# A change to a kernel

A Trainium2 kernel in raw Bass. Each change is traced through the code before it is run; then its result is given, and at the end why.

## The inputs

From the reference program:

~~~python
kernel_name = 'mk_decoder_postln_d2_seqx_r4_5a7e97'
~~~

The reference program's inputs, by name, type and shape:

~~~text
x: float32 [8, 256, 256]
ctx_1024: float32 [8, 256, 256]
L0_attn_in_proj: float32 [256, 64]
L0_attn_out_proj: float32 [64, 256]
L0_attn_frequencies: float32 [64]
L0_attn_decays: float32 [64]
L0_attn_ss_W: float32 [256, 256]
L0_attn_ss_b: float32 [256]
L0_attn_gate_W: float32 [256, 256]
L0_attn_gate_b: float32 [256]
L0_attn_fin_W: float32 [256, 256]
L0_attn_fin_b: float32 [256]
L0_xattn_Wq: float32 [256, 256]
L0_xattn_Wk: float32 [256, 256]
L0_xattn_Wv: float32 [256, 256]
L0_xattn_Wo: float32 [256, 256]
L0_ffn_w_up: float32 [8, 1024, 256]
L0_ffn_w_down: float32 [8, 256, 1024]
L0_ffn_b_up: float32 [8, 1024]
L0_ffn_b_down: float32 [8, 256]
L0_ffn_w_router: float32 [8, 256]
L1_attn_w_qkv: float32 [256, 768]
L1_xattn_Wq: float32 [256, 256]
L1_xattn_bq: float32 [256]
L1_xattn_Wk: float32 [256, 256]
L1_xattn_bk: float32 [256]
L1_xattn_Wv: float32 [256, 256]
L1_xattn_bv: float32 [256]
L1_xattn_Wo: float32 [256, 256]
L1_xattn_bo: float32 [256]
L1_ffn_rw1: float32 [256, 256]
L1_ffn_rb1: float32 [256]
L1_ffn_rw2: float32 [256, 8]
L1_ffn_rb2: float32 [8]
L1_ffn_we1: float32 [8, 256, 1024]
L1_ffn_be1: float32 [8, 1024]
L1_ffn_we2: float32 [8, 1024, 256]
L1_ffn_be2: float32 [8, 256]
~~~

## The kernel

This version passes the check below. Parts that the changes do not touch are left out, as marked.

~~~python
from contextlib import ExitStack
import numpy as np
import concourse.bass as bass
from concourse import mybir
F32 = mybir.dt.float32
BF16 = mybir.dt.bfloat16
I32 = mybir.dt.int32
U32 = mybir.dt.uint32
ALU = mybir.AluOpType
ACT = mybir.ActivationFunctionType
AX = mybir.AxisListType
P = 128
B, S, D = 8, 256, 256
N = B * S
NT = N // P
QT = S // P
KC = D // P
NH, DK = 16, 16
HP = NH // 2
# ... lines 20 to 22 left out
E, U, TOPK = 8, 1024, 2
UC = U // P
# ... lines 25 to 28 left out
STEP = 16
class Core:
    def __init__(self, nc, stack):
        self.nc = nc
        self.stack = stack
# ... lines 34 to 39 left out
    def sb(self, name, shape, dtype=F32):
        return self.stack.enter_context(self.nc.sbuf_tensor(name, shape, dtype))
    def ps(self, name, shape=(P, 512), dtype=F32):
        return self.stack.enter_context(self.nc.psum_tensor(name, list(shape), dtype))
    def sem(self, name):
        self.sems.append(self.nc.alloc_semaphore(name))
        return self.sems[-1]
def fold(ap, n):
    return ap.rearrange("p (n c) -> p n c", n=n)
def spread(ap, n, axis):
    shape = list(ap.shape)
    shape.insert(axis, n)
    return ap.unsqueeze(axis).broadcast_to(shape)
def batch_of(x_all, i):
    step = QT * D // STEP
    return x_all[:, bass.ds(i * step, QT * D)]
# ... lines 56 to 58 left out
def wait_reuse(engine, sem, value):
    if not (isinstance(value, int) and value <= 0):
        engine.wait_ge(sem, value)
def each_batch(engine, body, last=(B - 1) * STEP):
    body(0)
    with engine.Fori(STEP, last + 1, STEP) as i:
        body(i)
class Norm:
# ... lines 67 to 72 left out
        self.summed = core.sem(f"{tag}_summed")
# ... lines 74 to 77 left out
        self.done = core.sem(f"{tag}_done")
        self.carrier = core.sem(f"{tag}_norm_carrier")
    def vector_moments(self, nc, dve, i):
        dve.wait_ge(self.summed, i + STEP)
        for qt in range(QT):
# ... lines 83 to 86 left out
        for qt in range(QT):
            last = nc.vector.bn_aggr(self.moments[:, qt, :], self.stats[:, qt, :])
        last.then_inc(self.moments_ready, STEP)
    def pool_rstd(self, nc, pool, i, minus_half):
        pool.wait_ge(self.moments_ready, i + STEP)
        nc.gpsimd.tensor_scalar(self.var[:, :], self.moments[:, :, 1], EPS, None, ALU.add)\
            .then_inc(self.var_ready, STEP)
        pool.wait_ge(self.var_ready, i + STEP)
        nc.gpsimd.tensor_tensor(self.rstd[:, :], self.var[:, :], minus_half[:, 0:QT], ALU.pow)\
            .then_inc(self.rstd_ready, STEP)
    def vector_scale(self, nc, dve, i, x_all, batch=None):
        dve.wait_ge(self.rstd_ready, i + STEP)
        for qt in range(QT):
            last = nc.vector.tensor_scalar(tile_of(x_all, i if batch is None else batch, qt),
                                           self.y[:, qt, :], self.moments[:, qt, 0:1],
                                           self.rstd[:, qt:qt + 1],
                                           ALU.subtract, ALU.mult)
        last.then_inc(self.done, STEP)
def kernel_spectrum(nc, a, g, mx):
    with ExitStack() as stack:
        core = Core(nc, stack)
# ... lines 108 to 122 left out
        const = core.sb("const", [P, 4 * P + 3 + NH // KC])
# ... lines 124 to 126 left out
        loaded = core.sem("p0_loaded")
# ... lines 128 to 133 left out
        with nc.Block() as block:
            @block.sync
            def _(sp):
                sp.dma_start(mode[:, 0:1], a["decays"]).then_inc(loaded, 16)
                sp.dma_start(mode[:, 1:2], a["frequencies"]).then_inc(loaded, 16)
                sp.dma_start(lag[:, :], a["lag"]).then_inc(loaded, 16)
                sp.dma_start(w_in[:, :], a["in_projT"]).then_inc(loaded, 16)
                sp.dma_start(w_out[:, :], a["out_proj"]).then_inc(loaded, 16)
                mx.load_transforms(sp, a)
                mx.load_weights(sp, a)
# ... lines 144 to 162 left out
            def _(dve):
# ... lines 164 to 191 left out
                nc.vector.tensor_tensor(modes[:, :], wave[:, :], decay_env[:, :], ALU.mult).then_inc(v, 1)
                dve.wait_ge(spec_done, 1)
                half = KC * D
                nc.vector.tensor_copy(mx.spec_re[:, :], re_ps[:, 0:half])
                nc.vector.tensor_copy(mx.spec_re2[:, :], re_ps[:, 0:half])
                nc.vector.tensor_copy(mx.spec_im[:, :], im_ps[:, 0:half]).then_inc(v, 1)
# ... lines 198 to 215 left out
            def _(pool):
                nc.gpsimd.memset(g.minus_half[:, :], -0.5)
                nc.gpsimd.memset(g.minus_one[:, :], -1.0)
                nc.gpsimd.memset(g.ones16[:, :], 1.0)
                nc.gpsimd.memset(g.ones_row[:, :], 1.0)
                pool.wait_ge(g.const_loaded, 16)
                nc.gpsimd.tensor_copy(g.ident[:, :], const[:, 0:P])
                nc.gpsimd.tensor_copy(g.ident16[:, :], const[:, 0:P])
                nc.gpsimd.tensor_copy(g.before16[:, :], const[:, P:2 * P])
                for h in range(2):
                    nc.gpsimd.tensor_copy(g.causal16[:, h, :], const[:, 2 * P:3 * P])
                nc.gpsimd.tensor_copy(g.pair_mask[:, :], const[:, 3 * P:3 * P + 2])
# ... lines 228 to 233 stand in the diff
        xb = core.sb("m_xb", [P, QT, D])
        xT = core.sb("m_xT", [P, KC, S])
        prod = core.sb("m_prod", [P, 4, KC * D])
        yf = core.sb("m_yf", [P, NF, D])
        yT = core.sb("m_yT", [P, KC, S])
        ssT = core.sb("m_ssT", [P, KC, S])
        gateT = core.sb("m_gateT", [P, KC, S])
        mixT = core.sb("m_mixT", [P, KC, S])
        xr = core.sb("m_xr", [P, QT, D])
        norm = Norm(core, "m")
        ps_xT, ps_re, ps_im, ps_gate, ps_y, ps_ss, ps_out = (core.ps(f"m_ps{n}") for n in range(7))
        xb_ready, xT_ps, xT_ready, u_ps, prod_ready, yf_ready = (
            core.sem(f"m_{n}") for n in ("xb_ready", "xT_ps", "xT_ready", "u_ps", "prod_ready", "yf_ready"))
        gate_ps, gate_ready, y_ps, yT_ready, ss_ps, ss_ready, mix_ready, out_ps, xr_ready = (
            core.sem(f"m_{n}") for n in ("gate_ps", "gate_ready", "y_ps", "yT_ready", "ss_ps", "ss_ready",
                                         "mix_ready", "out_ps", "xr_ready"))
        last_base = (B - 1) * STEP
        with nc.Block() as block:
            @block.sync
            def _(sp):
                load_later(sp)
            @block.gpsimd
            def _(pool):
# ... lines 257 to 263 left out
                def back(i):
                    wait_reuse(pool, norm.summed, i)
                    nc.gpsimd.tensor_tensor(xr[:, :, :], fold(batch_of(g.x_all, i), QT),
                                            spread(mx.fin_b[:, :], QT, 1), ALU.add).then_inc(xr_ready, STEP)
                pool.wait_ge(g.x_loaded, 16)
                pool.wait_ge(mx.loaded, mx.loads)
# ... lines 270 to 278 left out
            def _(pe):
                def front(j):
                    pe.wait_ge(xb_ready, j + STEP)
# ... lines 282 to 303 left out
                def inverse(i):
# ... lines 305 to 320 left out
                def project(i):
# ... lines 322 to 342 left out
            def _(act):
                def take(j):
                    act.wait_ge(xT_ps, j + STEP)
                    wait_reuse(act, gate_ps, j)
                    nc.scalar.activation(xT[:, :, :], fold(ps_xT[:, :], KC), ACT.Copy).then_inc(xT_ready, STEP)
# ... lines 348 to 376 left out
            def _(dve):
                def take(j):
                    wait_reuse(dve, u_ps, j)
                    nc.vector.tensor_copy(xb[:, :, :].rearrange("p t c -> p (t c)"), batch_of(g.x_all, j))\
                        .then_inc(xb_ready, STEP)
# ... lines 382 to 395 left out
                def back(i, following=None):
                    dve.wait_ge(out_ps, i + STEP)
                    dve.wait_ge(xr_ready, i + STEP)
                    wait_reuse(dve, norm.done, i)
                    nc.vector.tensor_tensor(norm.y[:, :, :], fold(ps_out[:, :], QT), xr[:, :, :], ALU.add)\
                        .then_inc(norm.summed, STEP)
# ... lines 402 to 406 left out
                dve.wait_ge(mx.loaded, mx.loads)
                take(0)
                spectrum(0)
                take(STEP)
                def batch(i):
                    spectrum(i + STEP)
                    mix(i)
                    back(i, i + 2 * STEP)
                each_batch(dve, batch, last_base - 2 * STEP)
                spectrum(last_base)
                mix(last_base - STEP)
# ... lines 418 to 423 stand in the diff
    HALF = UNITS // KC
    PAIRS = HP // KC
    GROUP = 1 if top else PAIRS
    PROBS = 2 if top else 4
    TURNED = 2 * GROUP
    LAG = 1 if top else 2
    AHEAD = 2 if top else 3
    def unit(u):
        u %= UNITS
        return u // HALF, u // PAIRS % QT, u % PAIRS
    def keys(qt):
        return qt + 1 if causal else QT
    with ExitStack() as stack:
        core = Core(nc, stack)
        xb = core.sb(f"{tag}_xb", [P, QT, D])
        xT = core.sb(f"{tag}_xT", [P, KC, S])
        cT = core.sb(f"{tag}_cT", [P, KC, S]) if cross else xT
        qT = core.sb(f"{tag}_qT", [P, KC, S])
        kz = core.sb(f"{tag}_kz", [P, KC, 2 if top else NH // KC, S])
        val = core.sb(f"{tag}_val", [P, QT, HP * 4 * DK])
# ... lines 444 to 449 left out
        inverse = core.sb(f"{tag}_inverse", [P, PROBS, 2])
        neg_max = core.sb(f"{tag}_neg_max", [P, 4, 2])
        ctxT = core.sb(f"{tag}_ctxT", [P, KC, S])
# ... lines 453 to 460 left out
        carrier = core.sem(f"{tag}_carrier")
        bq_ready = core.sem(f"{tag}_bq_ready")
        norm = Norm(core, tag)
# ... lines 464 to 466 left out
        j_bank = [core.ps(f"{tag}_j{n}") for n in range(2)]
        (xb_ready, cT_loaded, xT_ps, xT_ready, q_ready, qk_ps, k_ready, v_ps, v_ready, s_ps, s_read, max_ready,
         topk_ready, top_step, neg_ready, kept_ready, dropped_ready, subtracted, inverse_ready, p_ready, tp_ps,
         pt_ready, av_ps, ctx_ready, o_ps, residual_ready, val_zeroed, bk_ready) = (
            core.sem(f"{tag}_{n}") for n in (
# ... lines 472 to 475 left out
        last_base = (B - 1) * STEP
        def probT(u):
            if top:
                return turned_weights[:, u % TURNED, :, :, :]
            _, qt, j = unit(u)
# ... lines 481 to 483 left out
        def o_bank(m):
            return o_banks[m][:, 0:S] if len(o_banks) == KC else o_banks[0][:, m * S:(m + 1) * S]
        def batches(engine, body):
            body(0, 0, True, False)
            assert (B - 2) % AHEAD == 0
            with engine.Fori(STEP, last_base - AHEAD * STEP + 1, AHEAD * STEP) as i:
                for n in range(AHEAD):
                    body(i + n * STEP if n else i, (n + 1) % AHEAD, False, False)
            body(last_base, (B - 1) % AHEAD, False, True)
        with nc.Block() as block:
            @block.sync
            def _(sp):
                def load(j):
                    wait_reuse(sp, v_ps, j)
                    b_rows = KC * P // STEP
                    src = a["ctxT"][bass.ds(j * b_rows, KC * P), :]
                    sp.dma_start(cT[:, :, :], src.rearrange("(k p) s -> p k s", p=P)).then_inc(cT_loaded, 16)
# ... lines 501 to 506 left out
            def _(pool):
                def take(j):
                    wait_reuse(pool, xT_ps, j)
                    nc.gpsimd.tensor_copy(xb[:, :, :].rearrange("p t c -> p (t c)"), batch_of(g.x_all, j))\
                        .then_inc(xb_ready, STEP)
                def residual(i):
# ... lines 513 to 538 left out
                def body(i, n, first, last):
# ... lines 540 to 550 left out
            def _(pe):
                def turn_x(j):
                    pe.wait_ge(xb_ready, j + STEP)
                    wait_reuse(pe, v_ready, j)
                    for k in range(KC):
                        for t in range(QT):
                            last = nc.tensor.transpose(j_bank[1][:, k * S + t * P:k * S + (t + 1) * P],
                                                       xb[:, t, k * P:(k + 1) * P], g.ident[:, :])
                    last.then_inc(xT_ps, STEP)
# ... lines 560 to 575 left out
                def project_v(j, m, t):
# ... lines 577 to 588 left out
                def score(i, n, u):
                    m, qt, j = unit(u)
# ... lines 591 to 595 left out
                    seen = keys(qt) * P
                    out = fold(s_bank(n, u)[:, :], 2)[:, :, 0:seen]
                    if top:
                        rows = slice(32 * j, 32 * j + 32)
                        moving = kz[rows, m, :, 0:seen]
                    else:
                        rows = slice(0, P)
# ... lines 603 to 700 left out
                def take_x(j):
                    act.wait_ge(xT_ps, j + STEP)
                    wait_reuse(act, v_ps, j)
                    nc.scalar.activation(xT[:, :, :], fold(j_bank[1][:, :], KC), ACT.Copy)\
                        .then_inc(xT_ready, STEP)
# ... lines 706 to 775 left out
                def context(i, m):
                    act.wait_ge(av_ps, i + (m + 1) * HALF)
                    if m == 0:
                        wait_reuse(act, o_ps, i)
                    nc.scalar.activation(ctxT[:, m, :], o_bank(m), ACT.Copy).then_inc(ctx_ready, HALF)
# ... lines 781 to 822 left out
                def maxima(i, n, u):
                    seen = keys(unit(u)[1]) * P
                    dve.wait_ge(s_ps, i + u + 1)
                    nc.vector.tensor_reduce(neg_max[:, u % 4, :], fold(s_bank(n, u)[:, :], 2)[:, :, 0:seen],
                                            AX.X, ALU.max, negate=True).then_inc(max_ready, 1)
# ... lines 828 to 859 left out
                def add(i):
                    dve.wait_ge(o_ps, i + STEP)
                    dve.wait_ge(residual_ready, i + STEP)
                    nc.vector.tensor_tensor(norm.y[:, :, :], fold(j_bank[0][:, :], QT), norm.y[:, :, :], ALU.add)\
                        .then_inc(norm.summed, STEP)
# ... lines 865 to 899 left out
        core = Core(nc, stack)
        xb = core.sb(f"{tag}_xb", [P, 2, QT, D])
        xT = core.sb(f"{tag}_xT", [P, 2, KC, S])
# ... lines 903 to 905 left out
        xb_ready, xT_ps, xT_ready, hid_ps, hid_ready, logit_ps, logit_ready, x_stored = (
            core.sem(f"{tag}_{n}") for n in ("xb_ready", "xT_ps", "xT_ready", "hid_ps", "hid_ready", "logit_ps",
                                             "logit_ready", "x_stored"))
        with nc.Block() as block:
            @block.sync
            def _(sp):
                w.load(sp)
                sp.dma_start(x_rows.rearrange("(t p) c -> p t c", p=P), fold(g.x_all[:, :], NT))\
                    .then_inc(x_stored, 16)
                sp.dma_start(r.bias_up[:, :], w.b_up.broadcast_to([P, E * U])).then_inc(r.bias_loaded, 16)
                sp.wait_ge(x_stored, 16)
# ... lines 917 to 988 left out
                def take(i, s):
                    wait_reuse(dve, xT_ps, i - STEP)
                    nc.vector.tensor_copy(xb[:, s, :, :].rearrange("p t c -> p (t c)"), batch_of(g.x_all, i))\
                        .then_inc(xb_ready, STEP)
# ... lines 993 to 1018 left out
        core = Core(nc, stack)
        top8 = core.sb(f"{tag}_top8", [P, NT, 8])
        index = core.sb(f"{tag}_index", [P, NT, 8], U32)
# ... lines 1022 to 1027 left out
        tiles = core.sb(f"{tag}_tiles", [P, 6, E])
# ... lines 1029 to 1033 left out
        at = core.sb(f"{tag}_at", [P, 3, TOPK * NT])
# ... lines 1035 to 1040 left out
        v, exp_ready, count_ps, hot_ready, placed_ready, token_ps = (
            core.sem(f"{tag}_{n}") for n in ("vector_step", "exp_ready", "count_ps", "hot_ready",
                                             "placed_ready", "token_ps"))
# ... lines 1044 to 1056 left out
            def _(act):
                act.wait_ge(v, 2)
                nc.scalar.activation(gap[:, 1, :], gap[:, 0, :], ACT.Exp).then_inc(exp_ready, 1)
# ... lines 1060 to 1156 left out
def expert_phase(nc, g, tag, r, b_down, x_rows, ys, func):
    with ExitStack() as stack:
        core = Core(nc, stack)
        xg = core.sb(f"{tag}_xg", [P, D])
        xgT = core.sb(f"{tag}_xgT", [P, KC, P])
        index = core.sb(f"{tag}_index", [P, 1], U32)
# ... lines 1163 to 1166 left out
        raw = core.sb(f"{tag}_raw", [P, U])
# ... lines 1168 to 1174 left out
        carrier, index_ready, raw_ready = (core.sem(f"{tag}_{n}") for n in ("carrier", "index_ready",
                                                                            "raw_ready"))
# ... lines 1177 to 1179 left out
        CH = U // 512
        last_tile = ROUTED - 1
        with nc.Block() as block:
# ... lines 1183 to 1213 left out
            def _(sp):
                sp.dma_start(bias_down[:, :], b_down.broadcast_to([P, E * D])).then_inc(bias_down_loaded, 16)
            @block.tensor
            def _(pe):
                def take(j):
                    pe.wait_ge(xg_loaded, (j + 1) * 16)
                    wait_reuse(pe, xgT_ready, j)
                    for k in range(KC):
                        last = nc.tensor.transpose(x_bank[:, k * P:(k + 1) * P], xg[:, k * P:(k + 1) * P],
                                                   g.ident[:, :])
                    last.then_inc(xgT_ps, 1)
# ... lines 1225 to 1279 left out
            def _(dve):
                def take(j):
                    dve.wait_ge(xgT_ps, j + 1)
                    wait_reuse(dve, up_ps, j * CH)
                    nc.vector.tensor_copy(xgT[:, :, :], fold(x_bank[:, 0:KC * P], KC)).then_inc(xgT_ready, 1)
                def turned(j):
                    for c in range(CH):
# ... lines 1287 to 1289 left out
                        half = UC // CH
# ... lines 1291 to 1325 left out
def combine_phase(nc, g, tag, r, ys, twice, out):
    with ExitStack() as stack:
        core = Core(nc, stack)
        rows = core.sb(f"{tag}_rows", [P, 2, TOPK, QT, D])
# ... lines 1330 to 1333 left out
        loaded = [core.sem(f"{tag}_loaded{n}") for n in range(2)]
        stored = core.sem(f"{tag}_stored")
        per_batch = TOPK * 16
        with nc.Block() as block:
            @block.scalar
            def _(act):
                def load(j, s):
                    wait_reuse(act, norms[s].summed, (j - s * STEP) // 2)
                    for k in range(TOPK):
                        act.dma_start(rows[:, s, k, :, :], ys[bass.ds(j * (S // STEP) + k * N, S), :]
                                      .rearrange("(t p) c -> p t c", p=P)).then_inc(loaded[s], 16)
# ... lines 1345 to 1350 left out
            def _(pool):
                with pool.Fori(0, B // 2 * STEP, STEP) as half:
                    for norm in norms:
                        norm.pool_rstd(nc, pool, half, g.minus_half)
            @block.vector
            def _(dve):
                def weigh(p, s):
                    i, half, norm = p + s * STEP, p // 2, norms[s]
# ... lines 1359 to 1388 left out
            def _(sp):
                if out is not None:
                    def store(p):
                        for s in range(2):
                            sp.wait_ge(norms[s].done, p // 2 + STEP)
                            sp.dma_start(out[bass.ds((p + s * STEP) * (S // STEP), S), :]
                                         .rearrange("(t p) c -> p t c", p=P),
                                         fold(batch_of(g.x_all, p + s * STEP), QT)).then_inc(stored, 16)
# ... lines 1397 to 1399 left out
                    sp.wait_ge(stored, B * 16)
class Weights:
    def __init__(self, core, a, tag, mats=(), cols=(), rows=(), narrow=()):
        self.loaded = core.sem(f"{tag}_loaded")
        self.parts = []
        tiles = {}
# ... lines 1406 to 1415 left out
        self.loads = 16 * len(self.parts)
        self.wq, self.wk, self.wv, self.wo = (tiles.get(name) for name in ("wq", "wk", "wv", "wo"))
        self.bq, self.bk, self.bv, self.bo = (tiles.get(name) for name in ("bq", "bk", "bv", "bo"))
        self.router, self.rw1, self.rb1, self.rb2 = (tiles.get(name) for name in ("router", "rw1", "rb1", "rb2"))
    def load(self, queue):
        for tile, source in self.parts:
            queue.dma_start(tile, source).then_inc(self.loaded, 16)
class Routing:
    def __init__(self, core, layer):
# ... lines 1425 to 1428 left out
        self.tokens = core.sb(f"{tag}_tokens", [P, ROUTED], U32)
        self.results = core.sb(f"{tag}_results", [P, ROUTED], U32)
        self.bias_up = core.sb(f"{tag}_bias_up", [P, E * U])
        self.logits = core.sb(f"{tag}_logits", [P, NT, E])
        self.bias_loaded = core.sem(f"{tag}_bias_loaded")
class Shared:
    def __init__(self, nc, core, a):
        self.nc, self.a = nc, a
        self.x_all = core.sb("x_all", [P, NT * D])
        self.w_up = core.sb("w_up", [P, E * KC * U])
        self.w_down = core.sb("w_down", [P, E * UC * D])
        self.ident = core.sb("ident", [P, P])
        self.ident16 = core.sb("ident16", [P, P], BF16)
# ... lines 1442 to 1447 stand in the diff
        self.row = core.sb("row", [P, 1])
        self.minus_half = core.sb("minus_half", [P, QT])
        self.ones_row = core.sb("ones_row", [1, P])
        self.minus_one = core.sb("minus_one", [P, 2])
        self.x_loaded = core.sem("x_loaded")
        self.const_loaded = core.sem("const_loaded")
        self.experts_loaded = core.sem("experts_loaded")
    def load_experts(self, queue, up, down):
        for e in range(E):
            queue.dma_start(fold(self.w_up[:, e * KC * U:(e + 1) * KC * U], KC),
                            up[e].rearrange("(k p) u -> p k u", p=P)).then_inc(self.experts_loaded, 16)
            queue.dma_start(fold(self.w_down[:, e * UC * D:(e + 1) * UC * D], UC),
                            down[e].rearrange("(n p) c -> p n c", p=P)).then_inc(self.experts_loaded, 16)
class Mixer:
    def __init__(self, core):
# ... lines 1463 to 1473 left out
        self.dft_loaded = core.sem("dft_loaded")
        self.loaded = core.sem("mixer_loaded")
        self.loads = 7 * 16
# ... lines 1477 to 1479 left out
    def load_transforms(self, queue, a):
        queue.dma_start(fold(self.idft[:, :], NF), a["idft"].rearrange("(t p) f -> p t f", p=P))\
            .then_inc(self.loaded, 16)
    def load_weights(self, queue, a):
        for tile, name, n in ((self.gate_w, "gate_wT", KC), (self.ss_w, "ss_wT", KC), (self.fin_w, "fin_wT", KC)):
            queue.dma_start(fold(tile[:, :], n), a[name].rearrange("(t p) f -> p t f", p=P))\
                .then_inc(self.loaded, 16)
        queue.dma_start(self.ss_b[:, :], a["ss_b"]).then_inc(self.loaded, 16)
        queue.dma_start(self.gate_b[:, :], a["gate_b"]).then_inc(self.loaded, 16)
        queue.dma_start(self.fin_b[:, :], a["fin_b"].broadcast_to([P, D])).then_inc(self.loaded, 16)
def decoder(nc, a, out):
    x_rows = [nc.dram_tensor(f"x_rows{n}", (N, D), F32) for n in range(2)]
    ys = [nc.dram_tensor(f"ys{n}", (TOPK * N + P, D), F32) for n in range(2)]
    with ExitStack() as stack:
        core = Core(nc, stack)
        g = Shared(nc, core, a)
        with ExitStack() as first:
            w0 = Weights(Core(nc, first), a, "c0", mats=(("wq", "L0_wqT"), ("wk", "L0_wkT"),
                                                         ("wv", "L0_wvT"), ("wo", "L0_woT")))
            with ExitStack() as early:
                mx = Mixer(Core(nc, early))
                def load_later(sp):
                    w0.load(sp)
# ... lines 1503 to 1517 stand in the diff
                         cols=(("bq", "L1_bq"), ("bk", "L1_bk")), rows=(("bv", "L1_bv"), ("bo", "L1_bo")))
            attention_phase(nc, a, g, "c1", wc, cross=True, causal=False, top=True,
                            project=True, scale=DK ** -0.5, load_own=True)
        experts(nc, a, g, 1, x_rows[1], ys[1], out)
def experts(nc, a, g, layer, x_rows, ys, out):
    with ExitStack() as stack:
        core = Core(nc, stack)
        r = Routing(core, layer)
        if layer == 0:
            w = Weights(core, a, "t0", narrow=(("router", "L0_router"),))
# ... lines 1528 to 1536 left out
def _laid_out(i):
# ... lines 1538 to 1550 left out
    const = np.zeros((P, 4 * P + 3 + NH // KC), np.float32)
# ... lines 1552 to 1598 left out
~~~

## The check

Each version is built for the chip and then run in the instruction-level simulator with its race detector on. The run must end, and the outputs must be finite and agree with the reference within bounds. A version can fail by a data race, a semaphore race, a deadlock, NaN or inf, wrong values, a read of memory that it has not written, or a refusal by the build. The simulator fills memory that was never written with NaN and refuses most reads of bytes that still belong to an earlier tile.

## Change 1, to the kernel above

~~~diff
--- before.py
+++ after.py
@@ -228,6 +228,9 @@
                 nc.gpsimd.tensor_copy(g.head_mask[:, :], const[:, 3 * P + 2:3 * P + 2 + NH // KC])
                 nc.gpsimd.tensor_copy(g.iota[:, :], const[:, 3 * P + 2 + NH // KC:-1])
                 nc.gpsimd.tensor_copy(g.row[:, :], const[:, 4 * P + 2 + NH // KC:])
+                for h in range(2):
+                    nc.gpsimd.tensor_scalar(g.causalT16[:, h, :], const[:, 3 * P + 2 + NH // KC:-1],
+                                            const[:, 4 * P + 2 + NH // KC:], -1e30, ALU.is_lt, ALU.mult)
 def mixer_phase(nc, a, g, mx, load_later):
     with ExitStack() as stack:
         core = Core(nc, stack)
@@ -418,6 +421,425 @@
                 back(last_base - STEP)
                 mix(last_base)
                 back(last_base)
+def twin_attention(nc, a, g, tag, w, *, cross, causal, project, scale, load_own=False, prefetch=None):
+    PAIRS = 4
+    HALF = 2 * PAIRS
+    WIDE = 2 * DK
+    ORDER = ("s0", "t0", "t1", "s1")
+    BANKS = ((0, 1, 2, 3), (4, 5, 0, 1), (2, 3, 4, 5), (0, 1, 2, 3),
+             (4, 5, 0, 1), (2, 3, 4, 5), (0, 1, 2, 3), (0, 1, 4, 5))
+    def first_key(qt):
+        return (qt + 1) * P if causal else S
+    def first_query(kt):
+        return kt * P if causal else 0
+    with ExitStack() as stack:
+        core = Core(nc, stack)
+        xb = core.sb(f"{tag}_xb", [P, QT, D])
+        xT = core.sb(f"{tag}_xT", [P, KC, S])
+        cT = core.sb(f"{tag}_cT", [P, KC, S]) if cross else xT
+        both = core.sb(f"{tag}_both", [P, KC, 2, S])
+        alone = core.sb(f"{tag}_alone", [P, KC, 2, 2, S])
+        val = core.sb(f"{tag}_val", [P, QT, NH * WIDE])
+        probT = core.sb(f"{tag}_probT", [P, QT, PAIRS, 2, S])
+        neg_max = core.sb(f"{tag}_neg_max", [P, KC, 2 * QT, PAIRS])
+        left = core.sb(f"{tag}_left", [P, 2, 2 * QT, PAIRS])
+        pieces = core.sb(f"{tag}_pieces", [P, 2 * QT, P], BF16)
+        maxT = core.sb(f"{tag}_maxT", [P, 2, S], BF16)
+        raw = core.sb(f"{tag}_raw", [P, QT * S])
+        inverse = core.sb(f"{tag}_inverse", [P, KC, NH])
+        ctx = core.sb(f"{tag}_ctx", [P, QT, D])
+        ctxT = core.sb(f"{tag}_ctxT", [P, KC, S]) if project else None
+        norm = Norm(core, tag)
+        banks = [core.ps(f"{tag}_b{n}") for n in range(6)]
+        o_bank = core.ps(f"{tag}_o")
+        j_bank = core.ps(f"{tag}_j")
+        (xb_ready, cT_loaded, xT_ps, xT_ready, qk_ps, qk_ready, v_ps, v_ready, s_ps, max_ready, split, pieces_ready,
+         max_ps, maxT_ready, t_ps, exp_ready, av_ps, raw_ready, token_ps, inverse_ready, ctx_ready, ct_ps,
+         ctxT_ready, tail_ps, filled) = (
+            core.sem(f"{tag}_{n}") for n in (
+                "xb_ready", "cT_loaded", "xT_ps", "xT_ready", "qk_ps", "qk_ready", "v_ps", "v_ready", "s_ps",
+                "max_ready", "split", "pieces_ready", "max_ps", "maxT_ready", "t_ps", "exp_ready", "av_ps",
+                "raw_ready", "token_ps", "inverse_ready", "ctx_ready", "ct_ps", "ctxT_ready", "tail_ps", "filled"))
+        last_base = (B - 1) * STEP
+        def earlier(i, m):
+            return (i, 0) if m else (i - STEP, 1)
+        def batches(engine, body):
+            body(0, 0, False)
+            body(STEP, 1, False)
+            with engine.Fori(2 * STEP, last_base - STEP + 1, STEP) as i:
+                body(i, 2, False)
+            body(last_base, 2, True)
+        with nc.Block() as block:
+            @block.sync
+            def _(sp):
+                def load(j):
+                    wait_reuse(sp, v_ps, j)
+                    b_rows = KC * P // STEP
+                    src = a["ctxT"][bass.ds(j * b_rows, KC * P), :]
+                    sp.dma_start(cT[:, :, :], src.rearrange("(k p) s -> p k s", p=P)).then_inc(cT_loaded, 16)
+                if cross:
+                    each_batch(sp, load)
+                if prefetch is not None:
+                    sp.wait_ge(w.loaded, w.loads)
+                    prefetch(sp)
+            @block.gpsimd
+            def _(pool):
+                def take(j):
+                    wait_reuse(pool, xT_ps, j)
+                    nc.gpsimd.tensor_copy(xb[:, :, :].rearrange("p t c -> p (t c)"), batch_of(g.x_all, j))\
+                        .then_inc(xb_ready, STEP)
+                def split_maxima(i, m):
+                    base = i + m * HALF
+                    pool.wait_ge(max_ready, base + HALF)
+                    wait_reuse(pool, max_ps, base)
+                    nc.gpsimd.tensor_copy(pieces[:, :, 0:P:32], neg_max[:, m, :, :]).then_inc(split, 2)
+                    pool.wait_ge(split, base + 2)
+                    nc.gpsimd.tensor_tensor(left[:, 0, :, :], neg_max[:, m, :, :], pieces[:, :, 0:P:32],
+                                            ALU.subtract).then_inc(split, 2)
+                    pool.wait_ge(split, base + 4)
+                    nc.gpsimd.tensor_copy(pieces[:, :, 1:P:32], left[:, 0, :, :]).then_inc(split, 2)
+                    pool.wait_ge(split, base + 6)
+                    nc.gpsimd.tensor_tensor(left[:, 1, :, :], left[:, 0, :, :], pieces[:, :, 1:P:32],
+                                            ALU.subtract).then_inc(split, 2)
+                    pool.wait_ge(split, base + 8)
+                    nc.gpsimd.tensor_copy(pieces[:, :, 2:P:32], left[:, 1, :, :]).then_inc(pieces_ready, HALF)
+                def residual(i):
+                    pool.wait_ge(ctx_ready, i + STEP)
+                    wait_reuse(pool, norm.done, i)
+                    nc.gpsimd.tensor_tensor(norm.y[:, :, :], ctx[:, :, :], fold(batch_of(g.x_all, i), QT), ALU.add)\
+                        .then_inc(norm.summed, STEP)
+                take(0)
+                nc.gpsimd.memset(pieces[:, :, :], 0.0).then_inc(filled, 1)
+                nc.gpsimd.memset(val[:, :, :], 1.0).then_inc(filled, 1)
+                pool.wait_ge(filled, 2)
+                def body(i, age, last):
+                    if not last:
+                        take(i + STEP)
+                    if project and age > 1:
+                        norm.pool_rstd(nc, pool, i - 2 * STEP, g.minus_half)
+                    split_maxima(i, 0)
+                    if not project and age > 0:
+                        residual(i - STEP)
+                    split_maxima(i, 1)
+                    if not project and age > 0:
+                        norm.pool_rstd(nc, pool, i - STEP, g.minus_half)
+                batches(pool, body)
+                if project:
+                    norm.pool_rstd(nc, pool, last_base - STEP, g.minus_half)
+                else:
+                    residual(last_base)
+                norm.pool_rstd(nc, pool, last_base, g.minus_half)
+            @block.tensor
+            def _(pe):
+                def turn_x(j):
+                    pe.wait_ge(xb_ready, j + STEP)
+                    for k in range(KC):
+                        for t in range(QT):
+                            last = nc.tensor.transpose(j_bank[:, k * S + t * P:k * S + (t + 1) * P],
+                                                       xb[:, t, k * P:(k + 1) * P], g.ident[:, :])
+                    last.then_inc(xT_ps, STEP)
+                def project_qk(j, m):
+                    for k in range(KC):
+                        nc.tensor.matmul(j_bank[:, 0:S], w.wq[:, k * D + m * P:k * D + (m + 1) * P],
+                                         xT[:, k, :], start=k == 0, stop=k == KC - 1)
+                    for k in range(KC):
+                        last = nc.tensor.matmul(j_bank[:, S:2 * S], w.wk[:, k * D + m * P:k * D + (m + 1) * P],
+                                                cT[:, k, :], start=k == 0, stop=k == KC - 1)
+                    last.then_inc(qk_ps, HALF)
+                def project_v(j):
+                    for t in range(QT):
+                        for k in range(KC):
+                            last = nc.tensor.matmul(j_bank[:, t * D:(t + 1) * D], cT[:, k, t * P:(t + 1) * P],
+                                                    w.wv[:, k * D:(k + 1) * D], start=k == 0, stop=k == KC - 1)
+                    last.then_inc(v_ps, STEP)
+                def bank_free(i, m, name, j):
+                    at = m * 4 + ORDER.index(name)
+                    absent = (1, 2) if isinstance(i, int) and i == 0 else ()
+                    n = at - 1
+                    while n in absent or BANKS[at][j] not in BANKS[n % 8]:
+                        n -= 1
+                    user, member = ORDER[n % 4], BANKS[n % 8].index(BANKS[at][j])
+                    base, half = (i if n >= 0 else i - STEP), n % 8 // 4
+                    if user[0] == "s":
+                        wait_reuse(pe, max_ready, base + half * HALF + int(user[1]) * PAIRS + member + 1)
+                    else:
+                        base, half = earlier(base, half)
+                        wait_reuse(pe, exp_ready, base + half * HALF + int(user[1]) * PAIRS + member + 1)
+                    return banks[BANKS[at][j]]
+                def score(i, m, qt):
+                    seen = first_key(qt)
+                    if qt == 0:
+                        pe.wait_ge(qk_ready, i + (m + 1) * HALF)
+                    used = []
+                    for j in range(PAIRS):
+                        rows = slice(32 * j, 32 * j + 32)
+                        used.append(fold(bank_free(i, m, f"s{qt}", j)[:, :], 2))
+                        last = nc.tensor.matmul(used[j][:, :, 0:seen], both[rows, m, 0, qt * P:(qt + 1) * P],
+                                                alone[rows, m, :, 1, 0:seen], start=True, stop=not causal)
+                        if not causal:
+                            last.then_inc(s_ps, 1)
+                    if causal:
+                        for j in range(PAIRS):
+                            nc.tensor.matmul(used[j][:, :, qt * P:(qt + 1) * P], g.ident16[:, :],
+                                             g.causal16[:, :, :], start=False, stop=True).then_inc(s_ps, 1)
+                def turn_maxima(i, m):
+                    pe.wait_ge(pieces_ready, i + (m + 1) * HALF)
+                    for c in range(2 * QT):
+                        last = nc.tensor.matmul(j_bank[:, c * P:(c + 1) * P], pieces[:, c, :], g.ident16[:, :],
+                                                start=True, stop=True)
+                    last.then_inc(max_ps, HALF)
+                def mirror(i, m, kt, at):
+                    seen = first_query(kt)
+                    used = []
+                    for j in range(PAIRS):
+                        rows = slice(32 * j, 32 * j + 32)
+                        used.append(fold(bank_free(at[0], at[1], f"t{kt}", j)[:, :], 2))
+                        nc.tensor.matmul(used[j][:, :, seen:S], both[rows, m, 1, kt * P:(kt + 1) * P],
+                                         alone[rows, m, :, 0, seen:S], start=True, stop=False)
+                    if causal:
+                        for j in range(PAIRS):
+                            nc.tensor.matmul(used[j][:, :, kt * P:(kt + 1) * P], g.ident16[:, :],
+                                             g.causalT16[:, :, :], start=False, stop=False)
+                    if kt == 0:
+                        pe.wait_ge(maxT_ready, i + (m + 1) * HALF)
+                    for j in range(PAIRS):
+                        rows = slice(32 * j, 32 * j + 32)
+                        nc.tensor.matmul(used[j][:, :, seen:S], g.ones16[rows, :], maxT[rows, :, seen:S],
+                                         start=False, stop=True).then_inc(t_ps, 1)
+                def gather(i, m):
+                    pe.wait_ge(v_ready, i + STEP)
+                    wait_reuse(pe, raw_ready, i + m * HALF)
+                    pe.wait_ge(exp_ready, i + (m + 1) * HALF)
+                    regions = ((0, P, 1), (P, S, 2)) if causal else ((0, S, QT),)
+                    for t in range(2):
+                        for begin, end, tiles in regions:
+                            for kt in range(tiles):
+                                for hh in range(4):
+                                    head = m * HALF + t * 4 + hh
+                                    last = nc.tensor.matmul(
+                                        o_bank[32 * hh:32 * hh + 32, t * S + begin:t * S + end],
+                                        val[:, kt, head * WIDE:(head + 1) * WIDE],
+                                        probT[:, kt, 2 * t + hh // 2, hh % 2, begin:end],
+                                        start=kt == 0, stop=kt == tiles - 1)
+                    last.then_inc(av_ps, HALF)
+                def to_tokens(i, m):
+                    pe.wait_ge(raw_ready, i + (m + 1) * HALF)
+                    for qt in range(QT):
+                        for t in range(2):
+                            c = (qt * 2 + t) * P
+                            last = nc.tensor.transpose(j_bank[:, c:c + P],
+                                                       raw[:, t * S + qt * P:t * S + (qt + 1) * P], g.ident[:, :])
+                    last.then_inc(token_ps, HALF)
+                def turn_context(i):
+                    pe.wait_ge(ctx_ready, i + STEP)
+                    for k in range(KC):
+                        for t in range(QT):
+                            last = nc.tensor.transpose(j_bank[:, k * S + t * P:k * S + (t + 1) * P],
+                                                       ctx[:, t, k * P:(k + 1) * P], g.ident[:, :])
+                    last.then_inc(ct_ps, STEP)
+                def tail(i):
+                    pe.wait_ge(ctxT_ready, i + STEP)
+                    for qt in range(QT):
+                        for k in range(KC):
+                            last = nc.tensor.matmul(j_bank[:, qt * D:(qt + 1) * D], ctxT[:, k, qt * P:(qt + 1) * P],
+                                                    w.wo[:, k * D:(k + 1) * D], start=k == 0, stop=k == KC - 1)
+                    last.then_inc(tail_ps, STEP)
+                turn_x(0)
+                pe.wait_ge(w.loaded, w.loads)
+                if cross:
+                    pe.wait_ge(cT_loaded, STEP)
+                pe.wait_ge(xT_ready, STEP)
+                project_qk(0, 0)
+                pe.wait_ge(filled, 2)
+                def body(i, age, last):
+                    score(i, 0, 0)
+                    if age > 0:
+                        if project and age > 1:
+                            pe.wait_ge(ctxT_ready, i - STEP)
+                        to_tokens(i - STEP, 0)
+                        pe.wait_ge(ctx_ready, i - STEP + HALF)
+                        turn_maxima(i - STEP, 1)
+                        mirror(i - STEP, 1, 0, (i, 0))
+                        if project and age > 1:
+                            tail(i - 2 * STEP)
+                        mirror(i - STEP, 1, 1, (i, 0))
+                    if project and age > 1:
+                        pe.wait_ge(norm.summed, i - STEP)
+                    project_qk(i, 1)
+                    score(i, 0, 1)
+                    if age > 0:
+                        gather(i - STEP, 1)
+                    pe.wait_ge(qk_ready, i + STEP)
+                    project_v(i)
+                    score(i, 1, 0)
+                    pe.wait_ge(v_ready, i + STEP)
+                    if age > 0:
+                        to_tokens(i - STEP, 1)
+                        pe.wait_ge(ctx_ready, i)
+                    turn_maxima(i, 0)
+                    mirror(i, 0, 0, (i, 1))
+                    if not last:
+                        turn_x(i + STEP)
+                    mirror(i, 0, 1, (i, 1))
+                    if not last:
+                        if cross:
+                            pe.wait_ge(cT_loaded, i + 2 * STEP)
+                        pe.wait_ge(xT_ready, i + 2 * STEP)
+                        project_qk(i + STEP, 0)
+                    score(i, 1, 1)
+                    gather(i, 0)
+                    if project and age > 0:
+                        if not last:
+                            pe.wait_ge(qk_ready, i + STEP + HALF)
+                        turn_context(i - STEP)
+                batches(pe, body)
+                if project:
+                    pe.wait_ge(ctxT_ready, last_base)
+                to_tokens(last_base, 0)
+                pe.wait_ge(ctx_ready, last_base + HALF)
+                turn_maxima(last_base, 1)
+                mirror(last_base, 1, 0, (B * STEP, 0))
+                if project:
+                    tail(last_base - STEP)
+                mirror(last_base, 1, 1, (B * STEP, 0))
+                gather(last_base, 1)
+                if project:
+                    pe.wait_ge(norm.summed, last_base)
+                to_tokens(last_base, 1)
+                if project:
+                    turn_context(last_base)
+                    tail(last_base)
+            @block.scalar
+            def _(act):
+                if load_own:
+                    w.load(act)
+                def queries_keys(j, m):
+                    act.wait_ge(qk_ps, j + (m + 1) * HALF)
+                    wait_reuse(act, t_ps, j + (m + 1) * HALF - STEP)
+                    nc.scalar.activation(both[:, m, :, :], fold(j_bank[:, :], 2), ACT.Copy)
+                    for h in range(2):
+                        last = nc.scalar.activation(alone[:, m, h, :, :], fold(j_bank[:, :], 2), ACT.Copy,
+                                                    scale=g.pair_mask[:, h:h + 1])
+                    last.then_inc(qk_ready, HALF)
+                def maxima(i, m):
+                    act.wait_ge(max_ps, i + (m + 1) * HALF)
+                    wait_reuse(act, t_ps, i + m * HALF)
+                    nc.scalar.activation(maxT[:, :, :], fold(j_bank[:, :], 2), ACT.Copy).then_inc(maxT_ready, HALF)
+                def exponentials(i, m, kt, at):
+                    seen = first_query(kt)
+                    wait_reuse(act, av_ps, i + m * HALF)
+                    for j in range(PAIRS):
+                        act.wait_ge(t_ps, i + m * HALF + kt * PAIRS + j + 1)
+                        src = fold(banks[BANKS[at * 4 + ORDER.index(f"t{kt}")][j]][:, :], 2)
+                        nc.scalar.activation(probT[:, kt, j, :, seen:S], src[:, :, seen:S], ACT.Exp, scale=scale)\
+                            .then_inc(exp_ready, 1)
+                def raw_context(i, m):
+                    act.wait_ge(av_ps, i + (m + 1) * HALF)
+                    wait_reuse(act, token_ps, i + m * HALF)
+                    nc.scalar.activation(raw[:, :], o_bank[:, :], ACT.Copy).then_inc(raw_ready, HALF)
+                queries_keys(0, 0)
+                def body(i, age, last):
+                    for m in range(KC):
+                        if m or age > 0:
+                            b, half = earlier(i, m)
+                            maxima(b, half)
+                            exponentials(b, half, 0, m)
+                            exponentials(b, half, 1, m)
+                        if m == 0:
+                            queries_keys(i, 1)
+                        elif not last:
+                            queries_keys(i + STEP, 0)
+                        if m or age > 0:
+                            raw_context(b, half)
+                batches(act, body)
+                maxima(last_base, 1)
+                exponentials(last_base, 1, 0, 0)
+                exponentials(last_base, 1, 1, 0)
+                raw_context(last_base, 1)
+            @block.vector
+            def _(dve):
+                def maximum(i, m, qt, j):
+                    seen = first_key(qt)
+                    dve.wait_ge(s_ps, i + m * HALF + qt * PAIRS + j + 1)
+                    if qt == 0 and j == 0:
+                        wait_reuse(dve, pieces_ready, i + (m + 1) * HALF - STEP)
+                    src = fold(banks[BANKS[m * 4 + ORDER.index(f"s{qt}")][j]][:, :], 2)
+                    nc.vector.tensor_reduce(neg_max[:, m, qt:2 * QT:QT, j], src[:, :, 0:seen],
+                                            AX.X, ALU.max, negate=True).then_inc(max_ready, 1)
+                def take_x(j):
+                    dve.wait_ge(xT_ps, j + STEP)
+                    wait_reuse(dve, v_ps, j)
+                    nc.vector.tensor_copy(xT[:, :, :], fold(j_bank[:, :], KC)).then_inc(xT_ready, STEP)
+                def values(j):
+                    dve.wait_ge(v_ps, j + STEP)
+                    wait_reuse(dve, av_ps, j)
+                    nc.vector.tensor_copy(val[:, :, :].rearrange("p t (n c) -> p t n c", c=WIDE)[:, :, :, 0:DK],
+                                          j_bank[:, :].rearrange("p (t n c) -> p t n c", t=QT, c=DK))\
+                        .then_inc(v_ready, STEP)
+                def normalize(i, m):
+                    dve.wait_ge(token_ps, i + (m + 1) * HALF)
+                    tokens = j_bank[:, :].rearrange("p (n c) -> p n c", c=WIDE)
+                    nc.vector.reciprocal(inverse[:, m, :], tokens[:, :, DK]).then_inc(inverse_ready, HALF)
+                    dve.wait_ge(inverse_ready, i + (m + 1) * HALF)
+                    wait_reuse(dve, ct_ps if project else norm.summed, i)
+                    nc.vector.tensor_tensor(
+                        ctx[:, :, m * P:(m + 1) * P].rearrange("p t (n c) -> p t n c", c=DK),
+                        j_bank[:, :].rearrange("p (t n c) -> p t n c", t=QT, c=WIDE)[:, :, :, 0:DK],
+                        spread(fold(inverse[:, m, :], QT), DK, 3), ALU.mult).then_inc(ctx_ready, HALF)
+                def context(i):
+                    dve.wait_ge(ct_ps, i + STEP)
+                    wait_reuse(dve, tail_ps, i)
+                    nc.vector.tensor_copy(ctxT[:, :, :], fold(j_bank[:, :], KC)).then_inc(ctxT_ready, STEP)
+                def add(i):
+                    dve.wait_ge(tail_ps, i + STEP)
+                    wait_reuse(dve, norm.done, i)
+                    nc.vector.tensor_tensor(norm.y[:, :, :], fold(j_bank[:, :], QT), fold(batch_of(g.x_all, i), QT),
+                                            ALU.add).then_inc(norm.summed, STEP)
+                dve.wait_ge(filled, 2)
+                take_x(0)
+                def body(i, age, last):
+                    maximum(i, 0, 0, 0)
+                    if age > 0:
+                        normalize(i - STEP, 0)
+                    for j in range(1, PAIRS):
+                        maximum(i, 0, 0, j)
+                    if age > 1:
+                        if project:
+                            add(i - 2 * STEP)
+                            norm.vector_moments(nc, dve, i - 2 * STEP)
+                        else:
+                            norm.vector_scale(nc, dve, i - 2 * STEP, g.x_all)
+                    for j in range(PAIRS):
+                        maximum(i, 0, 1, j)
+                    values(i)
+                    maximum(i, 1, 0, 0)
+                    if age > 0:
+                        normalize(i - STEP, 1)
+                    for j in range(1, PAIRS):
+                        maximum(i, 1, 0, j)
+                    if not last:
+                        take_x(i + STEP)
+                    if project and age > 1:
+                        norm.vector_scale(nc, dve, i - 2 * STEP, g.x_all)
+                    for j in range(PAIRS):
+                        maximum(i, 1, 1, j)
+                    if age > 0:
+                        if project:
+                            context(i - STEP)
+                        else:
+                            norm.vector_moments(nc, dve, i - STEP)
+                batches(dve, body)
+                normalize(last_base, 0)
+                if project:
+                    add(last_base - STEP)
+                    norm.vector_moments(nc, dve, last_base - STEP)
+                norm.vector_scale(nc, dve, last_base - STEP, g.x_all)
+                normalize(last_base, 1)
+                if project:
+                    context(last_base)
+                    add(last_base)
+                norm.vector_moments(nc, dve, last_base)
+                norm.vector_scale(nc, dve, last_base, g.x_all)
 def attention_phase(nc, a, g, tag, w, *, cross, causal, top, project, scale,
                     load_own=False, prefetch=None):
     UNITS = QT * HP
@@ -1442,6 +1864,7 @@
         self.before16 = core.sb("before16", [P, P], BF16)
         self.ones16 = core.sb("ones16", [P, P], BF16)
         self.causal16 = core.sb("causal16", [P, 2, P], BF16)
+        self.causalT16 = core.sb("causalT16", [P, 2, P], BF16)
         self.pair_mask = core.sb("pair_mask", [P, 2])
         self.head_mask = core.sb("head_mask", [P, NH // KC])
         self.iota = core.sb("iota", [P, P])
@@ -1503,15 +1926,14 @@
                     g.load_experts(sp, a["L0_up"], a["L0_down"])
                 kernel_spectrum(nc, a, g, mx)
                 mixer_phase(nc, a, g, mx, load_later)
-            attention_phase(nc, a, g, "c0", w0, cross=True, causal=True, top=False, project=True,
-                            scale=DK ** -0.5)
+            twin_attention(nc, a, g, "c0", w0, cross=True, causal=True, project=True, scale=DK ** -0.5)
         experts(nc, a, g, 0, x_rows[0], ys[0], out)
         with ExitStack() as second:
             ws = Weights(Core(nc, second), a, "s1", mats=(("wq", "L1_wq"), ("wk", "L1_wk"), ("wv", "L1_wv")))
             def prefetch(sp):
                 g.load_experts(sp, a["L1_up"], a["L1_down"])
-            attention_phase(nc, a, g, "s1", ws, cross=False, causal=False, top=False, project=False,
-                            scale=D ** -0.5, load_own=True, prefetch=prefetch)
+            twin_attention(nc, a, g, "s1", ws, cross=False, causal=False, project=False,
+                           scale=D ** -0.5, load_own=True, prefetch=prefetch)
         with ExitStack() as third:
             wc = Weights(Core(nc, third), a, "c1", mats=(("wq", "L1_wqT"), ("wk", "L1_wkT"),
                                                          ("wv", "L1_wvT"), ("wo", "L1_woT")),
~~~

### Trace

1. The diff, hunk by hunk.
 - Spectrum Pool block: two `tensor_scalar` instructions write `g.causalT16`.
 - New `twin_attention`: new SBUF tiles; PSUM `banks[0..5]`, `o_bank`, `j_bank`; 25 semaphores plus those of `Norm`; the static table `BANKS`; `batches` with bodies 0, 16, Fori 32..96, 112, then an epilogue on each engine.
 - `Shared`: adds `causalT16`, [P,2,P] bf16.
 - `decoder`: c0 and s1 now call `twin_attention`; c1 keeps the old phase.

2. Mask. `const[:, 3*P+10:-1]` is P columns wide, since const has 4P+11, and the pointer scalar is the last column. The result is (iota < row) * -1e30. The mirrored scores have keys on partitions and queries on columns, so this masks query < key. That is the right orientation if the constant holds indices as its names say; the lines that fill it are left out. Its readers run in a later Block.

3. Does it fit? SBUF bytes per partition in c0:
 - `x_all` 16384 + `w_up` 65536 + `w_down` 65536 = 147456.
 - Small shared tiles: 512+256+256+256+512+512+8+32+512+4+8+512+8 = 3388, giving 150844.
 - w0: 4 × 2048, giving 159036.
 - Phase: xb, xT, cT 6144; both 4096; alone 8192; val 4096; probT 16384; neg_max 128; left 128; pieces 1024; maxT 1024; raw 2048; inverse 128; ctx 2048; ctxT 2048 = 47488, giving 206524.
 - Norm: y 2048 and roughly 100 of statistics, about 208700.
 The Trainium skill's SBUF page puts usable space near 208 KiB = 212992, so about 4 KB remains. PSUM is 6+1+1 = 8 banks, exactly full.

4. Do the matmuls form legal groups? `score` uses K=32 rows per pair and writes bank j of its set, so different row tiles write different banks. `gather` writes quadrant 32*hh with `start=kt == 0`. Per quadrant its groups run one after another (columns 0:128, then 128:256 over two key tiles), so no open group loses its written bits. Each group is complete before the next start. The three bf16 pieces in rows 32j+0..2, zeros elsewhere by memset, sum through `g.ones16[rows, :]` to the negated maximum. This holds.

5. Is `j_bank` protected between writers? In body i, `score(i,0,0)` waits `qk_ready` i+8 before `to_tokens(i-16,0)`; then `ctx_ready` i-8 before `turn_maxima`; `maxT_ready` inside `mirror` before `tail`; `norm.summed` i-16 before `project_qk(i,1)`; `qk_ready` i+16 before `project_v`; `v_ready` i+16 before `to_tokens(i-16,1)`; `ctx_ready` i before `turn_maxima(i,0)`; `xT_ready` i+32 before the next `project_qk`. In c0 `turn_context` waits `qk_ready` i+24, and the next body waits `ctxT_ready` i. Every reader is covered.

6. Operand reuse. `queries_keys(j,m)` waits `t_ps` j+8(m+1)-16, the end of the former mirror of that half. `exponentials` waits `av_ps`, `raw_context` waits `token_ps`, and `split_maxima` waits `max_ps` base. `neg_max` is refilled only after `pieces_ready` of the previous batch. For Pool's own chain, each dependent read waits on `split` base+2, +4, +6, +8. These close.

7. Counts for the bank release. `maximum` adds 1 for each of 2 halves × 2 tiles × 4 pairs, so `max_ready` gains 16 per batch. The order m, qt, j matches the formula `base + half * HALF + int(user[1]) * PAIRS + member + 1`. `exp_ready` likewise gains 8 per half, and `earlier` maps position half 0 to the previous batch's half 1.

8. First trip of `bank_free`: i=0, `absent = (1, 2)`, since no mirror occupies positions 1 and 2. `score(0,0,1)` is at=3 with banks 0..3; n=2 and 1 are skipped, and n=0 gives `max_ready` 1..4. Those arrive. Searches with n<0 give values ≤ 0, and `wait_reuse` drops them.

9. Middle trip, i=32: `mirror(16,1,0,(32,0))` is at=1 with banks (4,5,0,1). Pair 0, bank 4: n=0 does not hold it; n=-1 is `BANKS[7]=(0,1,4,5)`, member 2, base 16, so the value is 16+8+4+2+1 = 31. Pair 2, bank 0: n=0 holds it, user `s0`, member 0, value 32+0+0+0+1 = 33. `score(32,0,0)` ran just before, and DVE's `maximum(32,0,0,0)` provides 33. Correct there.

10. Last body, i=112: DVE runs `maximum` for all 16 slots, so `max_ready` ends at 112+16 = 128. DVE's epilogue holds `normalize`, `add`, moments, scale and `context`, and no `maximum`.

11. What does the PE epilogue ask for? It calls `mirror(last_base, 1, 0, (B * STEP, 0))`, so `bank_free(128, 0, "t0", j)` has at = 0*4+1 = 1. `absent = (1, 2) if isinstance(i, int) and i == 0 else ()` gives an empty tuple for i=128.
 - j=0, bank 4: n=-1, base 112, value 127, reached.
 - j=1, bank 5: member 3, value 128, reached.
 - j=2, bank 0: n=0, `BANKS[0]=(0,1,2,3)` contains it and 0 is not in `absent`. User `s0`, base stays 128 as n >= 0, value 128+0+0+0+1 = 129.

12. Could 129 ever arrive? The only increment of `max_ready` is `.then_inc(max_ready, 1)` in `maximum`, run 8 × 16 = 128 times. No score exists for a batch at 128, and the epilogue never calls `score`. PE therefore stands for ever on `wait_ge(max_ready, 129)`. Does `wait_reuse` drop it? It skips only an int ≤ 0.

13. Consequences: ACT's `exponentials(112,1,0,0)` gets `t_ps` for none of that half, because the increments follow the loop that collects all four banks. Then `av_ps`, `token_ps` and `ctx_ready` stop, and Pool and DVE stall too. Pair 3 would ask for 130. The same epilogue serves s1, but c0 stops first.

14. Could something earlier stop the run or raise a race? The main body waits checked in steps 5 to 9 are reached: ACT's `queries_keys(i,1)` precedes its `raw_context`, and PE issues `project_qk(i,1)` after `mirror(i-16,1,1)`; DVE's `take_x(i+16)` follows `turn_x` in PE without needing later PE work. cT is reloaded only after `v_ps` j. No earlier fault appears.

15. Weighing. The impossible wait of step 11 is unconditional, on every schedule, at the end of the c0 phase. Space is the other tight point; in c0 it has a few KB spare. The forecast is a hang of PE on `max_ready` 129, found either at build or in simulation.

Verdict before the run: it deadlocks (chance of passing: 3 in 100).

### Result

The version deadlocked.

~~~text
DeadlockException: Deadlock detected!
simulate(): machine quiescent with 44 timeline(s) still parked — deadlock:
  core 0 I-1653: parked on SemWait { wait: SyncWait { sync_type: semaphore, id: 120, ant_name: Some("c0_max_ready"), wait_mode: sem_ge_imm, wait_value: Some(129), wait_reg: None }, receive_overhead_ns: 29 }
  core 0 I-1981: parked on SemWait { wait: SyncWait { sync_type: semaphore, id: 125, ant_name: Some("c0_t_ps"), wait_mode: sem_ge_imm, wait_value: Some(121), wait_reg: None }, receive_overhead_ns: 8 }
~~~

## Trying a fix

Steps 11 to 13 already found this fault. The message's first line is PE in the c0 epilogue, where `c0_max_ready` 129 is the value for `t0` pair 2. Its second line is ACT in `exponentials(112, 1, 0, 0)`, parked on `c0_t_ps` 112 + 8 + 0 + 0 + 1 = 121. `bank_free` needs position 0 absent at `B * STEP`.

~~~diff
--- before.py
+++ after.py
@@ -555,5 +555,7 @@
                 def bank_free(i, m, name, j):
                     at = m * 4 + ORDER.index(name)
-                    absent = (1, 2) if isinstance(i, int) and i == 0 else ()
+                    absent = ()
+                    if isinstance(i, int):
+                        absent = {0: (1, 2), B * STEP: (0,)}.get(i, ())
                     n = at - 1
                     while n in absent or BANKS[at][j] not in BANKS[n % 8]:
~~~

At 128 the search skips position 0. For `t0`, banks 0 and 1 then wait for `max_ready` 125 and 126, the true last readers. For `t1`, banks 2 and 3 would have asked for 131 and 132; they now reach position -2 and `exp_ready` 119 and 120, while banks 4 and 5 wait for 121 and 122. All arrive. Other bodies keep their waits and no space is added. The main risk is a fault in s1 or in values that c0's stop hid. Chance of passing: 88 in 100.

The patched version passed the check.

The run confirms the repair in the simulator, for c0 and for s1, which shares the epilogue; it was not run on a chip. The patch cures the fault: the two closing mirrors now wait for the last readers of their banks. It gives up no overlap and no part of the change. Every other value of `i` keeps its waits. The printed code shows no second place to mend.

## Why change 1 failed

The rule comes from the code: a wait must not exceed the sum of the increments. Before the change c0 and s1 ran `attention_phase`, where `score` takes its bank from `s_bank(n, u)`; the search by `bank_free` came with the change. The debugging-hangs page of the Trainium skill lists unsatisfiable semaphore waits as a cause of hangs, so a chip would hang too (not run).

The trace in hindsight. The forecast was right, and by the real cause. Step 11 decided it, with the cap from step 12; the second parked wait fits step 13. The result settles that the build accepted the c0 space and operands and that nothing stopped the run earlier in c0. The pass of the patched version supports steps 4 to 9 in the simulator. Steps 2 and 3 leaned on left-out lines, namely the constant's contents and the statistics tiles of `Norm`.

To carry over. When a helper computes semaphore waits by searching a cyclic bank table, evaluate it for the drained epilogue as well as the first trip, and compare each value with the total increments; positions that no instruction fills there must be skipped.
